# Expert-routed graph convolution with batch norm, then biased attention with normalisation

A Trainium2 kernel in raw Bass, and a series of changes to it. Each change is traced through the code, then its result is given.

The first block multiplies each quad of four graphs by its adjacency into PSUM, keeps the products in `big`, and routes every graph to one of four experts. The tensor engine then forms the expert products from high and low halves, while GpSimd sums z into `z_sums` and the vector engine sums its squares into `psSum`. From these sums it builds `bn` and spreads scale (k = 0) and shift (k = 1) of each expert into `tab`. The second block applies `tab` to z and runs attention and a second normalisation as a software pipeline over quads. Each engine has its own instruction stream, and named semaphores that count finished instructions order the streams.

## The inputs

The reference program's inputs, by name, type and shape:

~~~text
x: float32 [128, 64, 512]
adj: float32 [128, 64, 64]
L0_gnn_router_w: float32 [512, 4]
L0_gnn_router_b: float32 [4]
L0_gnn_expert_w: float32 [4, 512, 512]
L0_gnn_bn_gamma: float32 [4, 512]
L0_gnn_bn_beta: float32 [4, 512]
L1_gnn_Wq: float32 [512, 512]
L1_gnn_Wk: float32 [512, 512]
L1_gnn_Wv: float32 [512, 512]
L1_gnn_Wo: float32 [512, 512]
~~~

## The kernel

This version passes the check below. Parts that the changes do not touch are left out, as marked.

~~~python
from contextlib import ExitStack
import numpy as np
import concourse.bass as bass
from concourse import mybir
from concourse.bass import ds
F32 = mybir.dt.float32
F32R = mybir.dt.float32r
I32 = mybir.dt.int32
ALU = mybir.AluOpType
ACT = mybir.ActivationFunctionType
AX = mybir.AxisListType
P = 128
RING1 = 4
RINGZ = 4
EPS = 1e-5
class Quad:
    def __init__(self, k, i=None, unroll=1):
        self.k, self.i, self.unroll = k, i, unroll
    def __add__(self, n):
        return Quad(self.k + n, self.i, self.unroll)
    def value(self, per_quad, extra=0):
        if self.i is None:
            return per_quad * self.k + extra
        return self.i * (per_quad * self.unroll) + (per_quad * self.k + extra)
# ... lines 25 to 28 left out
    def slot(self, n):
        return self.k % n
    def half(self):
        return Quad(self.k // 2, self.i, self.unroll // 2)
    def before(self, n):
        return self.i is None and self.k < n
def steps(eng, body, first, loop_from, loop_to, last, unroll):
    for s in range(first, loop_from):
        body(Quad(s))
    assert (loop_to - loop_from) % unroll == 0
    if loop_to > loop_from:
        with eng.Fori(0, (loop_to - loop_from) // unroll) as i:
            for u in range(unroll):
                body(Quad(loop_from + u, i, unroll))
    for s in range(loop_to, last + 1):
        body(Quad(s))
def graph_layers(nc, x, adj, adjT, router_w, router_b, expert_w, gammaT, betaT, wqT, wkT, wvT, woT, out):
    B, N, D = x.shape
    E = expert_w.shape[0]
    H = 16
    HD = D // H
    C = D // P
    HC = P // HD
    NQ = B // 4
    SLOTS = B + E
    TILES = SLOTS // 2
    YG = C * N
    BIG = max(B + 1, P + 1) * YG
    SCALE = float(D) ** -0.5
# ... lines 58 to 62 left out
    z_dram = nc.dram_tensor("z_scratch", [B + SLOTS, N, D], F32, kind="Internal").ap()
    z_q = z_dram[0:B].rearrange("(q t g) n d -> q (g n) t d", t=2, g=2)
    outer = ExitStack()
    with outer:
        def sem(name):
            return outer.enter_context(nc.semaphore(name))
        ps = outer.enter_context(nc.psum_tensor("ps", [P, 8, 512], F32))
        def sb(stack, name, shape, dt=F32):
            return stack.enter_context(nc.sbuf_tensor(name, shape, dt))
# ... lines 72 to 95 left out
        def load_zx(sp, q):
            row = ds(q.value(1), 1)
            sp.dma_start(zx[:, 0, :, :], z_q[row].rearrange("a p t d -> (a p) t d")).then_inc(zx_loaded, 16)
            sp.dma_start(zx[:, 1, :, :], x_q[row].rearrange("a p t d -> (a p) t d")).then_inc(zx_loaded, 16)
        with ExitStack() as st:
            x_in = [big[:, (NQ - RING1 + m) * 4 * YG:(NQ - RING1 + m + 1) * 4 * YG].rearrange("p (t d) -> p t d", t=2)
# ... lines 102 to 133 left out
            same = early[0:B, SLOTS:SLOTS + B]
            empty = early[0:1, SLOTS + B:2 * SLOTS + B]
            tile_word = sb(st, "tile_word", [1, TILES], I32)
            place = sb(st, "place", [1, SLOTS], I32)
            tile_expert = sb(st, "tile_expert", [1, TILES], I32)
            inv_count = sb(st, "inv_count", [P, 2, E])
            fold = sb(st, "fold", [P, E])
            bn = sb(st, "bn", [P, 4, C, E])
            psY = [ps[:, 2 * m:2 * m + 2, :].rearrange("p b (c n) -> p (b c) n", c=2) for m in range(4)]
            psZ = [ps[:, t, :] for t in range(2)]
            psRow = ps[:, 2, :]
            psSmall = ps[:, 3, :]
            psSum = ps[:, 4:8, :]
            w_loaded = [sem(f"w_loaded{p}") for p in range(2)]
            w_high = sem("w_high")
            w_low = sem("w_low")
            small_loaded = sem("small_loaded")
# ... lines 151 to 160 left out
            sorted_ = sem("sorted")
            yh_done = sem("yh_done")
            yl_done = sem("yl_done")
            z_done = sem("z_done")
            z_copied = sem("z_copied")
            z_squared = sem("z_squared")
            z_sums_zeroed = sem("z_sums_zeroed")
            square_sums_zeroed = sem("square_sums_zeroed")
            z_summed = sem("z_summed")
            squares_summed = sem("squares_summed")
            z_stored = [sem(f"z_stored{m}") for m in range(RINGZ)]
            zeroed = sem("zeroed")
            raw2_loaded = [sem(f"raw2_loaded{m}") for m in range(4)]
            proj_high = sem("proj_high")
# ... lines 175 to 183 left out
            NJ = TILES // 2
            w_rows = expert_w.rearrange("e (c p) d -> (e c) p d", p=P)
            wh_c, wl_c = (w.rearrange("p e c d -> p (e c) d") for w in (w_h, w_l))
            NW = E * C
            PIECES = min(NW, NQ // 2)
            assert NQ % 4 == 0
            def graph_cols(q, t):
                return big[:, ds(q.value(4 * YG, 2 * t * YG), 2 * YG)].rearrange("p (g c n) -> p c g n", g=2, c=C)
            def keep_y(eng, op, q, t):
                eng.wait_ge(y_done, q.value(2, t + 1))
                src = psY[2 * q.slot(2) + t]
                op(xsum[:, :, ds(q.value(4, 2 * t), 2)], src[:, :, P:P + 2]).then_inc(y_kept[t], 1)
                op(graph_cols(q, t), src[:, :, 0:P].rearrange("p c (g n) -> p c g n", g=2)).then_inc(y_kept[t], 1)
            def act_copy(dst, src):
                return nc.scalar.activation(dst, src, ACT.Copy)
            def with_pieces(keep, split):
                def step(q):
                    keep(q)
                    if q.slot(2) == 1 and (q.i is not None or q.k // 2 < NW):
                        split(q.half())
                return step
            def row(tensor, reg):
                return tensor[:, ds(reg, 1), :].rearrange("p a d -> p (a d)")
            def expert_of(eng, j, t):
                return eng.value_load(tile_expert[0:1, ds(j.value(2, t), 1)], min_val=0, max_val=E - 1)
            def z_slot(j, t):
                return 2 * j.slot(2) + t
            def y_half(g):
                return big[:, ds(g * YG, YG)].rearrange("p (c n) -> p c n", c=C)
            def word_of(eng, j, t):
                return eng.value_load(tile_word[0:1, ds(j.value(2, t), 1)], min_val=0, max_val=B * 257 + (E - 1) * 65536)
            def graphs_in(word):
                return [nc.s_assert_within(g % 256, 0, B, skip_runtime_bounds_check_because="a graph's number or B was packed")
                        for g in (word, word // 256)]
            with nc.Block() as block:
                @block.sync
                def _(sp):
                    def load_x(q):
                        p = q.slot(RING1)
                        sp.dma_start(x_in[p], x_q[ds(q.value(1), 1)].rearrange("a p t d -> (a p) t d")).then_inc(x_loaded[p], 16)
                    def load_adj(q):
                        p = q.slot(RING1)
# ... lines 226 to 242 left out
                    sp.dma_start(rw[:], router_w.rearrange("(c p) e -> p c e", p=P)).then_inc(small_loaded, 16)
                    sp.dma_start(rb[:], router_b.rearrange("(a e) -> a e", a=1).to_broadcast([B, E])).then_inc(small_loaded, 16)
                    sp.dma_start(gT[:], gammaT.rearrange("(c p) e -> p c e", p=P)).then_inc(small_loaded, 16)
                    sp.dma_start(bT[:], betaT.rearrange("(c p) e -> p c e", p=P)).then_inc(small_loaded, 16)
                    def step(q):
                        sp.wait_ge(y_done, q.value(2, 2))
                        load_x(q + RING1)
                        if q.slot(2) == 1:
                            load_adj(q + (RING1 - 1))
                            load_weights(q.half() + 2)
# ... lines 253 to 274 left out
                def _(pool):
                    nc.gpsimd.memset(ident[:], 0.0).then_inc(ids, 1)
                    nc.gpsimd.memset(before, 0.0).then_inc(ids, 1)
                    nc.gpsimd.iota(slot_id_i[:], pattern=[[1, SLOTS]], base=0, channel_multiplier=0).then_inc(ids, 1)
                    nc.gpsimd.iota(graph_id_i[:], pattern=[[0, 1]], base=-B, channel_multiplier=1).then_inc(ids, 1)
                    pool.wait_ge(ids, 4)
                    nc.gpsimd.affine_select(out=ident[:], in_=ident[:], compare_op=ALU.not_equal, fill=1.0,
                                            base=0, pattern=[[-1, P]], channel_multiplier=1).then_inc(ids, 1)
                    nc.gpsimd.affine_select(out=before, in_=before, compare_op=ALU.is_ge, fill=1.0,
                                            base=0, pattern=[[1, B]], channel_multiplier=-1).then_inc(ids, 1)
                    nc.gpsimd.memset(minus_half[:], -0.5).then_inc(ids, 1)
                    pool.wait_ge(w_low, NW)
                    nc.gpsimd.memset(z_sums[:], 0.0).then_inc(z_sums_zeroed, 1)
                    pool.wait_ge(sorted_, 4)
                    pool.wait_ge(z_sums_zeroed, 1)
                    def add_z(j):
                        for t in range(2):
                            e = expert_of(pool, j, t)
                            pool.wait_ge(z_copied, j.value(2, t + 1))
                            if not (j.before(1) and t == 0):
                                pool.wait_ge(z_summed, j.value(2, t))
                            sums = row(z_sums, e)
                            nc.gpsimd.tensor_tensor(sums, sums, zs[:, z_slot(j, t), :], ALU.add).then_inc(z_summed, 1)
                    steps(pool, add_z, 0, 3, NJ, NJ - 1, 2)
                    pool.wait_ge(yl_done, 4 * NJ)
                    pool.wait_ge(yh_done, 4 * NJ)
                    for zeros in kz:
                        nc.gpsimd.memset(zeros, 0.0).then_inc(zeroed, 1)
                    pool.wait_ge(bn_step, 3)
                    pool.wait_ge(ids, 7)
                    nc.gpsimd.tensor_tensor(bn[:, 1, :, :], bn[:, 1, :, :],
                                            minus_half[:].rearrange("p (c e) -> p c e", c=C), ALU.pow).then_inc(bn_root, 1)
                    for zeros in vz:
                        nc.gpsimd.memset(zeros, 0.0).then_inc(zeroed, 1)
                    pool.wait_ge(zeroed, 4)
                @block.scalar
                def _(act):
                    def keep(q):
                        keep_y(act, act_copy, q, 0)
                    def high_part(n):
                        act.wait_ge(w_loaded[n.slot(2)], n.turn(2, 16, 16))
                        act_copy(row(wh_c, n.value(1)), raw[:, n.slot(2), :]).then_inc(w_high, 1)
                    steps(act, with_pieces(keep, high_part), 0, 0, NQ, NQ - 1, 4)
                    for n in range(PIECES, NW):
                        high_part(Quad(n))
                    act.wait_ge(sorted_, 4)
                    act.wait_ge(y_kept[0], 2 * NQ)
                    act.wait_ge(y_kept[1], 2 * NQ)
                    def y_high(j, t):
                        g = graphs_in(word_of(act, j, t))
                        if not j.before(1):
                            act.wait_ge(z_done, j.value(2, t - 1))
                        for h in range(2):
                            act_copy(yh[:, t, :, h * N:(h + 1) * N], y_half(g[h])).then_inc(yh_done, 1)
                    def z_out(j, t):
                        act.wait_ge(z_done, j.value(2, t + 1))
                        if not j.before(2):
                            act.wait_ge(z_stored[z_slot(j, t)], j.turn(2, 32))
                            act.wait_ge(z_summed, j.value(2, t - 3))
                        act_copy(zs[:, z_slot(j, t), :], psZ[t]).then_inc(z_copied, 1)
                        act.wait_ge(z_copied, j.value(2, t + 1))
                        if not (j.before(1) and t == 0):
                            act.wait_ge(squares_summed, j.value(2, t))
                        nc.scalar.activation(square[:], zs[:, z_slot(j, t), :], ACT.Square).then_inc(z_squared, 1)
                    def step(j):
                        for t in range(2):
                            y_high(j, t)
                            if not j.before(1):
                                z_out(j + -1, t)
                    steps(act, step, 0, 3, NJ, NJ - 1, 2)
                    for t in range(2):
                        z_out(Quad(NJ - 1), t)
                    act.wait_ge(squares_summed, TILES)
                    act_copy(square_sums[:, 0:2, :], psSum[:, 0:2, :]).then_inc(sums_set, 1)
                    def proj_high_part(m):
                        act.wait_ge(raw2_loaded[m], 16)
                        act_copy(w_h[:, m, :, :], raw2[:, m, :, :]).then_inc(proj_high, 1)
                    act.wait_ge(z_done, TILES)
                    act.wait_ge(rows_done, 1)
                    act_copy(rows[:, 0, :], ps[:, 0, :]).then_inc(rows_set, 1)
                    for m in range(4):
                        proj_high_part(m)
                    for k in range(2):
                        for e in range(E):
                            act.wait_ge(spread, k * E + e + 1)
                            act_copy(tab[:, k, e, :], ps[:, 4 + (k * E + e) % 4, :]).then_inc(tab_set, 1)
                @block.vector
                def _(dve):
                    nc.vector.memset(aT, 0.0).then_inc(consts1, 1)
                    dve.wait_ge(consts1, 1)
                    for g in range(2):
                        ins = nc.vector.memset(aT[g * N:(g + 1) * N, :, :, P + g:P + g + 1], 1.0)
# ... lines 367 to 381 left out
                    def link(ins):
                        chain[0] += 1
                        ins.then_inc(route, 1)
                        dve.wait_ge(route, chain[0])
                    dve.wait_ge(ids, 7)
                    dve.wait_ge(consts1, 2)
                    dve.wait_ge(small_loaded, 64)
                    nc.vector.tensor_copy(slot_id, slot_id_i[:])
                    nc.vector.tensor_copy(graph_id[:, 0:1], graph_id_i[:])
                    nc.vector.tensor_scalar(graph_id[:, 1:2], graph_id_i[:], 256.0, None, ALU.mult)
                    dve.wait_ge(scored, 1)
                    link(nc.vector.scalar_tensor_tensor(out=score[:], in0=psSmall[0:B, 0:E], scalar=1.0 / N, in1=rb[:],
                                                        op0=ALU.mult, op1=ALU.add))
                    link(nc.vector.tensor_reduce(best[:], score[:], AX.X, ALU.max))
                    link(nc.vector.scalar_tensor_tensor(out=hit[:], in0=score[:], scalar=best[:, 0:1], in1=eid[0:B, 0, :],
                                                        op0=ALU.is_ge, op1=ALU.mult))
                    link(nc.vector.tensor_reduce(ecol[:, 0:1], hit[:], AX.X, ALU.min))
                    nc.vector.tensor_scalar(ecol[:, 1:2], ecol[:, 0:1], float(E), None, ALU.add)
                    nc.vector.tensor_scalar(ecol[:, 2:3], ecol[:, 0:1], float(E), 65536.0, ALU.add, ALU.mult)
                    link(nc.vector.tensor_scalar(onehot[:], eid[0:B, 0, :], ecol[:, 0:1], None, ALU.is_equal))
                    for t in range(2):
                        dve.wait_ge(y_kept[t], 2 * NQ)
                    nc.vector.memset(psSum[:, 0:2, :], 0.0).then_inc(square_sums_zeroed, 1)
                    dve.wait_ge(route_pe, 1)
                    nc.vector.tensor_copy(expert[:], psRow[0:1, 0:B]).then_inc(sorted_, 1)
                    link(nc.vector.scalar_tensor_tensor(out=same, in0=psRow[0:B, 0:B], scalar=ecol[:, 1:2], in1=before,
                                                        op0=ALU.is_equal, op1=ALU.mult))
                    link(nc.vector.tensor_reduce(rank[:, 0:1], same, AX.X, ALU.add))
                    link(nc.vector.tensor_scalar(even_i[:], psRow[0:B, B:B + E], 1.0, None, ALU.add))
# ... lines 411 to 413 left out
                                                        op0=ALU.is_lt, op1=ALU.mult))
                    link(nc.vector.tensor_reduce(rank[:, 1:2], even[:], AX.X, ALU.add))
                    link(nc.vector.tensor_tensor(rank[:, 2:3], rank[:, 0:1], rank[:, 1:2], ALU.add))
                    link(nc.vector.tensor_scalar(slot_of, slot_id[0:B, :], rank[:, 2:3], None, ALU.is_equal))
                    link(nc.vector.tensor_scalar(inv_count[:, 0, :], psRow[:, B:B + E], float(N), 1.0, ALU.mult, ALU.max))
                    link(nc.vector.reciprocal(inv_count[:, 1, :], inv_count[:, 0, :]))
                    nc.vector.tensor_tensor(fold[:], ident[:, 0:P:P // E], inv_count[:, 1, :], ALU.mult)
                    nc.vector.memset(psSum[:, 2:4, :], 0.0).then_inc(square_sums_zeroed, 1)
                    dve.wait_ge(route_pe, 2)
                    nc.vector.tensor_scalar(tile_word[:], psSmall[0:1, SLOTS + TILES:SLOTS + 2 * TILES], float(B * 257), None,
                                            ALU.add).then_inc(sorted_, 1)
                    link(nc.vector.tensor_scalar(empty, slot_id[0:1, :], float(B), None, ALU.add))
                    link(nc.vector.scalar_tensor_tensor(out=empty, in0=psSmall[0:1, 0:SLOTS], scalar=0.0, in1=empty,
                                                        op0=ALU.is_equal, op1=ALU.mult))
                    nc.vector.scalar_tensor_tensor(out=place[:], in0=psSmall[0:1, 0:SLOTS], scalar=float(B), in1=empty,
                                                   op0=ALU.add, op1=ALU.max).then_inc(sorted_, 1)
                    nc.vector.tensor_copy(tile_expert[:], psSmall[0:1, SLOTS:SLOTS + TILES]).then_inc(sorted_, 1)
                    dve.wait_ge(sorted_, 4)
                    dve.wait_ge(square_sums_zeroed, 2)
                    def y_low(j, t):
                        word = word_of(dve, j, t)
                        g = graphs_in(word)
                        for h in range(2):
                            dve.wait_ge(yh_done, j.value(4, 2 * t + h + 1))
                            half = slice(h * N, (h + 1) * N)
                            nc.vector.tensor_tensor(yl[:, t, :, half], y_half(g[h]), yh[:, t, :, half], ALU.subtract).then_inc(yl_done, 1)
                        return word // 65536
                    def add_squares(j, t, e):
# ... lines 442 to 446 left out
                    def step(j):
                        for t in range(2):
                            e = y_low(j, t)
                            if not j.before(1):
                                add_squares(j + -1, t, e)
# ... lines 452 to 454 left out
                    dve.wait_ge(squares_summed, TILES)
                    nc.vector.tensor_copy(square_sums[:, 2:4, :], psSum[:, 2:4, :]).then_inc(sums_set, 1)
                    at = [0]
                    def bn_link(ins):
                        at[0] += 1
                        ins.then_inc(bn_step, 1)
                        dve.wait_ge(bn_step, at[0])
                    def low_part(m):
                        dve.wait_ge(proj_high, m + 1)
                        nc.vector.tensor_tensor(w_l[:, m, :, :], raw2[:, m, :, :], w_h[:, m, :, :], ALU.subtract).then_inc(proj_low, 1)
                    dve.wait_ge(rows_done, 2)
                    nc.vector.tensor_copy(rows[:, 1, :], ps[:, 1, :]).then_inc(rows_set, 1)
                    dve.wait_ge(folded, 1)
                    psF = psSmall[:, 0:C * 2 * E].rearrange("p (c k e) -> p k c e", k=2, e=E)
                    bn_link(nc.vector.tensor_copy(bn[:, 0:2, :, :], psF))
                    bn_link(nc.vector.tensor_tensor(bn[:, 2, :, :], bn[:, 0, :, :], bn[:, 0, :, :], ALU.mult))
                    flat = [bn[:, i, :, :].rearrange("p c e -> p (c e)") for i in range(4)]
                    bn_link(nc.vector.scalar_tensor_tensor(out=flat[1], in0=flat[1], scalar=EPS, in1=flat[2],
                                                           op0=ALU.add, op1=ALU.subtract))
                    low_part(0)
                    dve.wait_ge(bn_root, 1)
# ... lines 476 to 481 left out
                def _(pe):
                    def y_products(q):
# ... lines 484 to 486 left out
                        for t in range(2):
                            if not q.before(2):
                                pe.wait_ge(y_kept[t], q.value(2, -2))
                            for c in range(C):
                                ins = pe.matmul(psY[2 * q.slot(2) + t][:, c, 0:P + 2], x_in[p][:, t, c * P:(c + 1) * P],
# ... lines 492 to 496 left out
                    for t in range(2):
                        pe.wait_ge(y_kept[t], 2 * NQ)
                    pe.wait_ge(small_loaded, 64)
                    for c in range(C):
# ... lines 501 to 506 left out
                    pe.matmul(psRow[:, B:B + E], ones[0:B, :].to_broadcast([B, P]), onehot[:], start=True, stop=True,
                              skip_group_check=True).then_inc(route_pe, 1)
                    pe.wait_ge(route, 14)
                    pe.matmul(psSmall[0:1, 0:SLOTS], graph_id[0:B, 0:1], slot_of, start=True, stop=True, skip_group_check=True)
# ... lines 511 to 517 left out
                    pe.matmul(psSmall[0:1, words + 2:words + TILES], ecol[:, 2:3], slot_of[:, 0:SLOTS - 4:2],
                              start=False, stop=True, skip_group_check=True).then_inc(route_pe, 1)
                    pe.wait_ge(sorted_, 4)
                    pe.wait_ge(w_low, NW)
# ... lines 522 to 533 left out
                    def step(j):
                        products(j, 0)
                        products(j, 1)
# ... lines 537 to 545 left out
                            ins = pe.matmul(ps[part_e, k, :], ones[:].to_broadcast([P, P // E]), sums[:, e, :],
                                            start=True, stop=True, skip_group_check=True)
                        ins.then_inc(rows_done, 1)
                    pe.wait_ge(rows_set, 2)
                    for c in range(C):
                        for k in range(2):
                            n = (c * 2 + k) * E
                            ins = pe.matmul(psSmall[:, n:n + E], rows[:, k, c * P:(c + 1) * P], fold[:],
                                            start=True, stop=True, skip_group_check=True)
                    ins.then_inc(folded, 1)
                    for k in range(2):
                        pe.wait_ge(bn_step, 4 if k == 0 else 6)
                        for e in range(E):
                            n = k * E + e
                            if n >= 4:
                                pe.wait_ge(tab_set, n - 3)
                            for c in range(C):
                                ins = pe.matmul(ps[:, 4 + n % 4, c * P:(c + 1) * P], bn[:, 2 + k, c, e:e + 1].to_broadcast([P, P]),
                                                ident[:], start=True, stop=True, skip_group_check=True)
                            ins.then_inc(spread, 1)
        with ExitStack() as st:
# ... lines 567 to 587 left out
            RING_XT, RING_Q, RING_K, RING_V, RING_OT, RING_O = (1, 2), (3, 4, 5, 6), (7, 8, 9, 10), (11, 13), (12, 15), (14, 0)
            def ring(use):
                return ps[:, use % 4, :]
# ... lines 591 to 607 left out
            k_set = sem("k_set")
            v_set = sem("v_set")
            exp_done = sem("exp_done")
            pT_set = sem("pT_set")
            oTh_done = sem("oTh_done")
            bn_applied = sem("bn_applied")
            bn_first = [sem(f"bn_first{t}") for t in range(2)]
            root1 = sem("root1")
            root2 = sem("root2")
            shifted = sem("shifted")
            relu_res = sem("relu_res")
            stats1 = sem("stats1")
            aggr1 = sem("aggr1")
# ... lines 621 to 633 left out
            stats2 = sem("stats2")
            aggr2 = sem("aggr2")
            var2 = sem("var2")
            out_done = sem("out_done")
            def experts(eng, q, t):
                return [eng.value_load(expert[0:1, ds(q.value(4, 2 * t + g), 1)], min_val=0, max_val=E - 1) for g in range(2)]
            def first_batch_norm(eng, ops, t, e):
                for n, (k, g) in enumerate(((0, 0), (0, 1), (1, 0), (1, 1))):
                    if n:
                        eng.wait_ge(bn_first[t], n)
                    part_g = slice(g * N, (g + 1) * N)
                    zt = zx[part_g, 0, t, :]
                    ins = ops.tensor_tensor(zt, zt, tab[part_g, k, ds(e[g], 1), :].rearrange("p a d -> p (a d)"),
                                            (ALU.mult, ALU.add)[k])
                    if n < 3:
                        ins.then_inc(bn_first[t], 1)
                ins.then_inc(bn_applied, 4)
            def pipeline(eng, body, loop_to=NQ - 1):
                def step(s):
                    body(*(s + n if s.i is not None or 0 <= s.k + n < NQ else None for n in (1, 0, -1, -2)))
                steps(eng, step, -1, 3, loop_to, NQ + 1, 4)
            with nc.Block() as block:
                @block.sync
                def _(sp):
                    def store(q, t):
                        sp.wait_ge(out_done, q.value(2, t + 1))
                        sp.dma_start(out_q[ds(q.value(1), 1), t].rearrange("a p d -> (a p) d"), res[:, t, :]
                                     ).then_inc(out_stored[t], 16)
                    def body(a, b, c, d):
                        if b is not None:
                            if not b.before(1):
                                sp.wait_ge(adj2_done, b.value(1))
                            sp.dma_start(adj_in, adj_q[ds(b.value(1), 1)].rearrange("a p t m -> (a p) t m")
                                         ).then_inc(adj_loaded, 16)
                        if d is not None:
                            store(d, 1)
                        if a is not None and (a.i is not None or a.k + 1 < NQ):
                            sp.wait_ge(relu_res, a.value(2, 2))
                            load_zx(sp, a + 1)
                        if c is not None:
                            store(c, 0)
                    pipeline(sp, body, NQ - 5)
                    for t in range(2):
                        sp.wait_ge(out_stored[t], 16 * NQ)
                @block.gpsimd
                def _(pool):
                    def shift(q, t):
                        if q.i is not None or q.k + 2 < NQ:
                            pool.wait_ge(bn_applied, (q + 2).value(8, 4 * t + 4))
                        pool.wait_ge(max_done, q.value(2, t + 1))
                        pool.wait_ge(absmax_done, q.value(2, t + 1))
                        nc.gpsimd.tensor_tensor(sc[:, t, :, :], sc[:, t, :, :],
                                                mx[:, t, :].unsqueeze(2).to_broadcast([P, H, N]),
                                                ALU.subtract).then_inc(shifted, 1)
                    def batch_norm(q, t):
                        e = experts(pool, q, t)
                        pool.wait_ge(zx_loaded, q.value(32, 32))
                        if q.before(1):
                            first_batch_norm(pool, nc.gpsimd, t, e)
                            return
                        if t == 1 and not q.before(2):
                            pool.wait_ge(shifted, (q + -2).value(2, 1))
                        for k, op in enumerate((ALU.mult, ALU.add)):
                            for g in range(2):
                                rows = slice(g * N, (g + 1) * N)
                                zt = zx[rows, 0, t, :]
                                if k or g:
                                    pool.wait_ge(bn_applied, q.value(8, 4 * t + 2 * k + g))
                                nc.gpsimd.tensor_tensor(zt, zt, tab[rows, k, ds(e[g], 1), :].rearrange("p a d -> p (a d)"),
                                                        op).then_inc(bn_applied, 1)
                    def root(q, t):
                        pool.wait_ge(var2, q.value(2, t + 1))
                        nc.gpsimd.tensor_tensor(rs2[:, t:t + 1], ve2[:, t:t + 1], minus_half[:, 0:1], ALU.pow).then_inc(root2, 1)
                    def body(a, b, c, d):
                        if a is not None:
                            if not a.before(3):
                                pool.wait_ge(root2, (a + -3).value(2, 1))
                            if not a.before(1):
                                pool.wait_ge(root1, a.value(1))
                            batch_norm(a, 0)
                        if c is not None:
                            shift(c, 0)
                        if a is not None and not a.before(1):
                            batch_norm(a, 1)
                        if d is not None:
                            if a is not None:
                                pool.wait_ge(bn_applied, a.value(8, 8))
                            root(d, 1)
                        if c is not None:
                            shift(c, 1)
                        if a is not None:
                            pool.wait_ge(var1, a.value(1, 1))
                            nc.gpsimd.tensor_tensor(rs1, ve1, minus_half[:, 0:2], ALU.pow).then_inc(root1, 1)
                        if c is not None:
                            root(c, 0)
                    pipeline(pool, body)
# ... lines 730 to 773 left out
                    def body(a, b, c, d):
                        if b is not None:
                            transposed(b, 0)
                            transposed(b, 1)
                        if c is not None:
                            exponential(c, 0)
                        if b is not None:
                            for c_ in range(C):
                                q_out(b, c_)
                            k_out(b, 0)
                            k_out(b, 1)
                        if c is not None:
                            probs_out(c, 0)
                            exponential(c, 1)
                        if b is not None:
                            k_out(b, 2)
                            k_out(b, 3)
                            v_out(b, 0)
                        if c is not None:
                            probs_out(c, 1)
                            o_transposed(c, 0)
                        if b is not None:
                            v_out(b, 1)
                        if c is not None:
                            o_transposed(c, 1)
                    pipeline(act, body)
                @block.vector
                def _(dve):
                    nc.vector.memset(waiter, 0.0).then_inc(zeros2, 1)
                    dve.wait_ge(zeros2, 1)
                    def first_layer(a):
                        slot = a.slot(4)
                        for t in range(2):
# ... lines 807 to 809 left out
                            nc.vector.scalar_tensor_tensor(out=x1[:, slot, t, :], in0=zx[:, 0, t, :], scalar=0.0,
                                                           in1=zx[:, 1, t, :], op0=ALU.max, op1=ALU.add).then_inc(relu_res, 1)
                            dve.wait_ge(relu_res, a.value(2, t + 1))
                            nc.vector.bn_stats(st1[:, t, :], x1[:, slot, t, :]).then_inc(stats1, 1)
# ... lines 814 to 829 left out
                    def double_adj(c):
                        dve.wait_ge(adj_loaded, c.value(16, 16))
                        if not c.before(1):
                            dve.wait_ge(biased, c.value(2))
                        nc.vector.tensor_tensor(adj2, adj_in, adj_in, ALU.add).then_inc(adj2_done, 1)
                    def add_bias(c, t):
# ... lines 836 to 841 left out
                        nc.vector.scalar_tensor_tensor(out=sc[:, t, :, :], in0=psS.rearrange("p (h m) -> p h m", m=N), scalar=SCALE,
                                                       in1=adj2[:, t, :].unsqueeze(1).to_broadcast([P, H, N]),
                                                       op0=ALU.mult, op1=ALU.add).then_inc(biased, 1)
                    def maxima(c, t):
                        dve.wait_ge(biased, c.value(2, t + 1))
# ... lines 847 to 850 left out
                        nc.vector.tensor_reduce(amx[:, t, :], sc[:, t, :, :], AX.X, ALU.max,
                                                apply_absolute_value=True).then_inc(absmax_done, 1)
                    def totals(c, t):
                        dve.wait_ge(exp_done, c.value(2, t + 1))
# ... lines 855 to 862 left out
                        nc.vector.scalar_tensor_tensor(out=inv[:, t, :], in0=amx[:, t, :], scalar=0.0, in1=inv[:, t, :],
                                                       op0=ALU.is_gt, op1=ALU.mult).then_inc(inv_done, 1)
                    def normalise(c, t):
                        dve.wait_ge(pv_done, c.value(2, t + 1))
# ... lines 867 to 869 left out
                        for g in range(2):
                            rows = slice(g * N, (g + 1) * N)
                            nc.vector.tensor_tensor(
                                o[rows, t, :].rearrange("p (k j d) -> p k j d", j=2, d=HD),
                                psO[rows, :, g, :].rearrange("p k (j d) -> p k j d", d=HD),
                                inv[rows, t, :].rearrange("p (k j) -> p k j", j=2).unsqueeze(3).to_broadcast([N, H // 2, 2, HD]),
                                ALU.mult).then_inc(o_normed, 1)
                    def o_transposed_low(c, t):
                        dve.wait_ge(oTh_done, c.value(2, t + 1))
# ... lines 879 to 892 left out
                    def second_norm(c, t):
                        dve.wait_ge(root2, c.value(2, t + 1))
                        nc.vector.tensor_scalar(res[:, t, :], res[:, t, :], ag2[:, t, 0:1], rs2[:, t:t + 1],
                                                ALU.subtract, ALU.mult).then_inc(out_done, 1)
                    e = experts(dve, Quad(0), 1)
                    dve.wait_ge(zx_loaded, 32)
                    first_batch_norm(dve, nc.vector, 1, e)
                    def body(a, b, c, d):
                        if c is not None:
                            double_adj(c)
                            add_bias(c, 0)
                        if b is not None:
                            transposed_low(b, 0)
                            transposed_low(b, 1)
                        if c is not None:
                            maxima(c, 0)
                        if d is not None:
                            second_residual(d, 1)
                        if c is not None:
                            add_bias(c, 1)
                            maxima(c, 1)
                            totals(c, 0)
                        if d is not None:
                            second_norm(d, 1)
                        if a is not None:
                            first_layer(a)
                        if c is not None:
                            normalise(c, 0)
                            totals(c, 1)
                        if a is not None:
                            first_norm(a)
                        if c is not None:
                            o_transposed_low(c, 0)
                            normalise(c, 1)
                            second_residual(c, 0)
                            o_transposed_low(c, 1)
                            second_norm(c, 0)
                    pipeline(dve, body)
                @block.tensor
                def _(pe):
# ... lines 933 to 972 left out
                    def values(b, t):
                        pe.wait_ge(k_set, b.value(C, 1 if t == 0 else 3))
                        cols = slice(t * P, (t + 1) * P)
                        split_product(ring(RING_V[t]), lambda i: xTh[:, i, cols], lambda i: xTl[:, i, cols],
# ... lines 977 to 1006 left out
                    def body(a, b, c, d):
                        if c is not None:
                            scores(c, 0)
                        if b is not None:
                            transposes(b, 0)
                            transposes(b, 1)
                        if d is not None:
                            output(d, 1, (oTl_done, d.value(2, 1)))
                        if c is not None:
                            scores(c, 1)
                        if b is not None:
                            pe.wait_ge(xTl_done, b.value(2, 2))
                            if not b.before(2):
                                free = ((oTl_done, b.value(2, -2)), (res_done, b.value(2, -2)))
                            elif not b.before(1):
                                free = ((v_set, 1), (k_set, 2))
                            else:
                                free = ((xTl_done, 1), (xTl_done, 1))
                            free += ((xTl_done, b.value(2, 1)), (xTl_done, b.value(2, 2)))
                            for c_ in range(C):
                                project(b, 0, c_, RING_Q, q_done, *free[c_])
                            for c_ in range(2):
                                project(b, 1, c_, RING_K, k_done, q_set, b.value(C, c_ + 1))
                        if c is not None:
                            prob_transposes(c, 0)
                        if b is not None:
                            for c_ in range(2, C):
                                project(b, 1, c_, RING_K, k_done, q_set, b.value(C, c_ + 1))
                        if c is not None:
                            attend(c, 0)
                        if b is not None:
                            values(b, 0)
                        if c is not None:
                            prob_transposes(c, 1)
                            o_transposes(c, 0, (k_set, b.value(C, 2)) if b is not None else (res_done, c.value(2)))
                        if b is not None:
                            values(b, 1)
                        if c is not None:
                            attend(c, 1)
                            output(c, 0, (k_set, b.value(C, 4)) if b is not None else (res_done, c.value(2, -1)))
                            o_transposes(c, 1, (v_set, b.value(2, 1)) if b is not None else (oTl_done, c.value(2)))
                    pipeline(pe, body)
_IN = ["x", "adj", "adjT", "router_w", "router_b", "expert_w", "gammaT", "betaT", "wqT", "wkT", "wvT", "woT"]
def kernel(x, adj, L0_gnn_router_w, L0_gnn_router_b, L0_gnn_expert_w, L0_gnn_bn_gamma, L0_gnn_bn_beta,
# ... lines 1051 to 1061 left out
    for name in _IN:
        a = np.ascontiguousarray(laid_out[name])
        arrays[f"in_{name}"] = a
        args.append(nc.dram_tensor(f"in_{name}", a.shape, mybir.dt.from_np(a.dtype), kind="ExternalInput").ap())
    args.append(nc.dram_tensor("out_0", x.shape, F32, kind="ExternalOutput").ap())
# ... lines 1067 to 1070 left out
~~~

## The check

Each version is built for the chip and then run in the instruction-level simulator with its race detector on. The run must end, and the outputs must be finite and agree with the reference within bounds. A version can fail by a data race (a PSUM bank conflict among them), a semaphore race, a deadlock, NaN or inf, wrong values, a read of memory that it has not written, or a refusal by the build. The simulator fills memory that was never written with NaN and refuses most reads of bytes that still belong to an earlier tile.

## Change 1, to the kernel above

~~~diff
--- before.py
+++ after.py
@@ -298,13 +298,12 @@
                     steps(pool, add_z, 0, 3, NJ, NJ - 1, 2)
                     pool.wait_ge(yl_done, 4 * NJ)
                     pool.wait_ge(yh_done, 4 * NJ)
-                    for zeros in kz:
-                        nc.gpsimd.memset(zeros, 0.0).then_inc(zeroed, 1)
+                    nc.gpsimd.memset(kz[0], 0.0).then_inc(zeroed, 1)
                     pool.wait_ge(bn_step, 3)
                     pool.wait_ge(ids, 7)
                     nc.gpsimd.tensor_tensor(bn[:, 1, :, :], bn[:, 1, :, :],
                                             minus_half[:].rearrange("p (c e) -> p c e", c=C), ALU.pow).then_inc(bn_root, 1)
-                    for zeros in vz:
+                    for zeros in (kz[1], *vz):
                         nc.gpsimd.memset(zeros, 0.0).then_inc(zeroed, 1)
                     pool.wait_ge(zeroed, 4)
                 @block.scalar
~~~

The change moves the memset of `kz[1]` from before GpSimd's wait on `bn_step` to after the `ALU.pow` that raises `bn_root`, ahead of the memsets of `vz`. Two things are to be checked: whether the bytes of `kz[1]` are free at the later point and zero before their first reader, and whether `zeroed` still reaches 4.

GpSimd passes `pool.wait_ge(yl_done, 4 * NJ)` and `pool.wait_ge(yh_done, 4 * NJ)` ahead of both places. Between the places its stream holds two waits and one `ALU.pow` on `bn[:, 1, :, :]`. In the kernel above, the zeros of `kz[1]` are written at the earlier place and must survive until attention, so no engine stores other data there in between, and none can still want the old bytes. They are idle at the later place too. The other limit is `pool.wait_ge(zeroed, 4)`. GpSimd's `first_batch_norm` of quad 0 follows that wait in its stream, and `x1`, the input of attention, is formed from the `zx` it normalises. The zeros are therefore in place before any key exists.

The increments of `zeroed` are one for `kz[0]`, one for `kz[1]` and two for `vz`, which makes 4. The waits in front of the moved memset ask for `bn_step` 3 and `ids` 7. The vector engine raises `bn_step` to 3 before its own `dve.wait_ge(bn_root, 1)`, and `bn_root` is raised ahead of the memset, so the count completes.

Verdict: it passes the check.

Result: the version passed the check.

## Change 2, to the kernel above

~~~diff
--- before.py
+++ after.py
@@ -137,10 +137,10 @@
             place = sb(st, "place", [1, SLOTS], I32)
             tile_expert = sb(st, "tile_expert", [1, TILES], I32)
             inv_count = sb(st, "inv_count", [P, 2, E])
-            fold = sb(st, "fold", [P, E])
             bn = sb(st, "bn", [P, 4, C, E])
             psY = [ps[:, 2 * m:2 * m + 2, :].rearrange("p b (c n) -> p (b c) n", c=2) for m in range(4)]
             psZ = [ps[:, t, :] for t in range(2)]
+            psT1 = [ps[:, 2 + k, :].rearrange("p (c e r) -> p c e r", c=C, e=E) for k in range(2)]
             psRow = ps[:, 2, :]
             psSmall = ps[:, 3, :]
             psSum = ps[:, 4:8, :]
@@ -417,7 +417,6 @@
                     link(nc.vector.tensor_scalar(slot_of, slot_id[0:B, :], rank[:, 2:3], None, ALU.is_equal))
                     link(nc.vector.tensor_scalar(inv_count[:, 0, :], psRow[:, B:B + E], float(N), 1.0, ALU.mult, ALU.max))
                     link(nc.vector.reciprocal(inv_count[:, 1, :], inv_count[:, 0, :]))
-                    nc.vector.tensor_tensor(fold[:], ident[:, 0:P:P // E], inv_count[:, 1, :], ALU.mult)
                     nc.vector.memset(psSum[:, 2:4, :], 0.0).then_inc(square_sums_zeroed, 1)
                     dve.wait_ge(route_pe, 2)
                     nc.vector.tensor_scalar(tile_word[:], psSmall[0:1, SLOTS + TILES:SLOTS + 2 * TILES], float(B * 257), None,
@@ -465,8 +464,9 @@
                     dve.wait_ge(rows_done, 2)
                     nc.vector.tensor_copy(rows[:, 1, :], ps[:, 1, :]).then_inc(rows_set, 1)
                     dve.wait_ge(folded, 1)
-                    psF = psSmall[:, 0:C * 2 * E].rearrange("p (c k e) -> p k c e", k=2, e=E)
-                    bn_link(nc.vector.tensor_copy(bn[:, 0:2, :, :], psF))
+                    by_expert = inv_count[:, 1, :].unsqueeze(1).to_broadcast([P, C, E])
+                    nc.vector.tensor_tensor(bn[:, 0, :, :], psT1[0][:, :, :, 0], by_expert, ALU.mult)
+                    bn_link(nc.vector.tensor_tensor(bn[:, 1, :, :], psT1[1][:, :, :, 0], by_expert, ALU.mult))
                     bn_link(nc.vector.tensor_tensor(bn[:, 2, :, :], bn[:, 0, :, :], bn[:, 0, :, :], ALU.mult))
                     flat = [bn[:, i, :, :].rearrange("p c e -> p (c e)") for i in range(4)]
                     bn_link(nc.vector.scalar_tensor_tensor(out=flat[1], in0=flat[1], scalar=EPS, in1=flat[2],
@@ -549,9 +549,8 @@
                     pe.wait_ge(rows_set, 2)
                     for c in range(C):
                         for k in range(2):
-                            n = (c * 2 + k) * E
-                            ins = pe.matmul(psSmall[:, n:n + E], rows[:, k, c * P:(c + 1) * P], fold[:],
-                                            start=True, stop=True, skip_group_check=True)
+                            ins = pe.transpose(psT1[k][:, c, :, :].rearrange("p e r -> p (e r)"), rows[:, k, c * P:(c + 1) * P],
+                                               ident[:])
                     ins.then_inc(folded, 1)
                     for k in range(2):
                         pe.wait_ge(bn_step, 4 if k == 0 else 6)
@@ -637,17 +636,16 @@
             out_done = sem("out_done")
             def experts(eng, q, t):
                 return [eng.value_load(expert[0:1, ds(q.value(4, 2 * t + g), 1)], min_val=0, max_val=E - 1) for g in range(2)]
-            def first_batch_norm(eng, ops, t, e):
-                for n, (k, g) in enumerate(((0, 0), (0, 1), (1, 0), (1, 1))):
+            def first_batch_norm(eng, ops, graphs, steps_done):
+                todo = [(k, *graph) for graph in graphs for k in range(2)]
+                for n, (k, t, g, e) in enumerate(todo):
                     if n:
-                        eng.wait_ge(bn_first[t], n)
-                    part_g = slice(g * N, (g + 1) * N)
-                    zt = zx[part_g, 0, t, :]
-                    ins = ops.tensor_tensor(zt, zt, tab[part_g, k, ds(e[g], 1), :].rearrange("p a d -> p (a d)"),
+                        eng.wait_ge(steps_done, n)
+                    half = slice(g * N, (g + 1) * N)
+                    zt = zx[half, 0, t, :]
+                    ins = ops.tensor_tensor(zt, zt, tab[half, k, ds(e, 1), :].rearrange("p a d -> p (a d)"),
                                             (ALU.mult, ALU.add)[k])
-                    if n < 3:
-                        ins.then_inc(bn_first[t], 1)
-                ins.then_inc(bn_applied, 4)
+                    ins.then_inc(*((steps_done, 1) if n + 1 < len(todo) else (bn_applied, len(todo))))
             def pipeline(eng, body, loop_to=NQ - 1):
                 def step(s):
                     body(*(s + n if s.i is not None or 0 <= s.k + n < NQ else None for n in (1, 0, -1, -2)))
@@ -689,7 +687,7 @@
                         e = experts(pool, q, t)
                         pool.wait_ge(zx_loaded, q.value(32, 32))
                         if q.before(1):
-                            first_batch_norm(pool, nc.gpsimd, t, e)
+                            first_batch_norm(pool, nc.gpsimd, [(0, g, e[g]) for g in range(2)], bn_first[0])
                             return
                         if t == 1 and not q.before(2):
                             pool.wait_ge(shifted, (q + -2).value(2, 1))
@@ -896,7 +894,7 @@
                                                 ALU.subtract, ALU.mult).then_inc(out_done, 1)
                     e = experts(dve, Quad(0), 1)
                     dve.wait_ge(zx_loaded, 32)
-                    first_batch_norm(dve, nc.vector, 1, e)
+                    first_batch_norm(dve, nc.vector, [(1, g, e[g]) for g in range(2)], bn_first[1])
                     def body(a, b, c, d):
                         if c is not None:
                             double_adj(c)
~~~

The change replaces the `fold` matmuls by transposes of `rows` into `psT1`, scales by `inv_count` on the vector engine, and has `first_batch_norm` go graph by graph. Two things are to be checked: whether column 0 of each expert's block in `psT1` times `inv_count` is the value `fold` gave, and whether `first_batch_norm` orders each add after its multiply and raises `bn_applied` by 4 at the end.

`ones[:].to_broadcast([P, P // E])` gives each expert 32 equal partitions, so `rows[32e + r]` is the same for every r. `fold` picked partition 32e and scaled it by `inv_count[32e, 1, e]`. The transposes put `rows[32e + r, k, c * P + d]` at `psT1[k][d, c, e, r]`, and column r = 0 is that same element. `inv_count` comes from counts broadcast to all 128 partitions, so its value on partition d is equal. Banks 2 and 3 were last read by routing, before `sorted_` reached 4. The Trainium skill's page "PSUM — Partial Sum Buffer" allows four transposes in one bank, since none accumulates, and says that matmuls complete in program order, so `folded` covers all eight. One linked product keeps `bn_step` at 1, and the unlinked one stands before it in the same queue, as the unlinked write of `ecol[:, 1:2]` stands before the linked `onehot` in the kernel above.

`todo` is multiply, add for graph 0, then multiply, add for graph 1. Step n waits for `steps_done` at n, which the n steps before it raise, so every add follows its multiply. The fourth step adds `len(todo)` = 4 to `bn_applied`. GpSimd calls it for t = 0 only and the vector engine for t = 1, which gives the 8 that quad 1 counts from.

Verdict: it passes the check.

Result: the version passed the check.

## Change 3, on top of change 2

~~~diff
--- before.py
+++ after.py
@@ -141,6 +141,7 @@
             psY = [ps[:, 2 * m:2 * m + 2, :].rearrange("p b (c n) -> p (b c) n", c=2) for m in range(4)]
             psZ = [ps[:, t, :] for t in range(2)]
             psT1 = [ps[:, 2 + k, :].rearrange("p (c e r) -> p c e r", c=C, e=E) for k in range(2)]
+            psTab = [ps[:, bank, :] for bank in (4, 5, 6, 7, 0, 1)]
             psRow = ps[:, 2, :]
             psSmall = ps[:, 3, :]
             psSum = ps[:, 4:8, :]
@@ -298,13 +299,12 @@
                     steps(pool, add_z, 0, 3, NJ, NJ - 1, 2)
                     pool.wait_ge(yl_done, 4 * NJ)
                     pool.wait_ge(yh_done, 4 * NJ)
-                    for zeros in kz:
-                        nc.gpsimd.memset(zeros, 0.0).then_inc(zeroed, 1)
+                    nc.gpsimd.memset(kz[0], 0.0).then_inc(zeroed, 1)
                     pool.wait_ge(bn_step, 3)
                     pool.wait_ge(ids, 7)
                     nc.gpsimd.tensor_tensor(bn[:, 1, :, :], bn[:, 1, :, :],
                                             minus_half[:].rearrange("p (c e) -> p c e", c=C), ALU.pow).then_inc(bn_root, 1)
-                    for zeros in vz:
+                    for zeros in (kz[1], *vz):
                         nc.gpsimd.memset(zeros, 0.0).then_inc(zeroed, 1)
                     pool.wait_ge(zeroed, 4)
                 @block.scalar
@@ -357,7 +357,7 @@
                     for k in range(2):
                         for e in range(E):
                             act.wait_ge(spread, k * E + e + 1)
-                            act_copy(tab[:, k, e, :], ps[:, 4 + (k * E + e) % 4, :]).then_inc(tab_set, 1)
+                            act_copy(tab[:, k, e, :], psTab[(k * E + e) % 6]).then_inc(tab_set, 1)
                 @block.vector
                 def _(dve):
                     nc.vector.memset(aT, 0.0).then_inc(consts1, 1)
~~~

The change has the scalar engine copy `tab` out of a six-bank list, `psTab`, and moves the memset of `kz[1]` to after the increment of `bn_root`. Two things are to be checked: whether `kz[1]` is free and zeroed in time at its later place, and whether each bank read through `psTab` is the one that the matmuls counted by `spread` filled for that table.

GpSimd's waits for `yl_done` and `yh_done` at `4 * NJ` stand before both places of the `kz[1]` memset. It still adds 1 to `zeroed`, so `kz[0]`, `kz[1]` and the two of `vz` make 4 ahead of `pool.wait_ge(zeroed, 4)`, and GpSimd's batch norm of quad 0, which attention needs, comes after that wait. This part holds.

The tensor engine still writes table n = k * E + e to `ps[:, 4 + n % 4, ...]`, while the scalar engine reads `psTab[n % 6]` from banks (4, 5, 6, 7, 0, 1). For n = 0 to 3 both name banks 4 to 7. For n = 4 the writer uses bank 4 and the reader bank 0; for n = 5 it is 5 against 1, for n = 6 it is 6 against 4, for n = 7 it is 7 against 5.

With four experts, n = 4 to 7 are the shifts, k = 1. Experts 0 and 1 receive the raw sums that `ps[part_e, k, :]` left in banks 0 and 1; experts 2 and 3 receive the shifts of experts 0 and 1. All these bytes are finite and their writes are counted by `rows_done` or `spread`, so the kernel ends and every graph adds a wrong shift.

Verdict: it gives wrong values.

Result: the version gave wrong values.

~~~text
output 0 (128, 64, 512): relative error 9.390e-01 (under 2e-2 is asked for); farthest at (77, 2, 422): -2.2351064682006836 for 5.866868019104004
~~~

## Change 4, on top of change 2

~~~diff
--- before.py
+++ after.py
@@ -464,9 +464,8 @@
                     dve.wait_ge(rows_done, 2)
                     nc.vector.tensor_copy(rows[:, 1, :], ps[:, 1, :]).then_inc(rows_set, 1)
                     dve.wait_ge(folded, 1)
-                    by_expert = inv_count[:, 1, :].unsqueeze(1).to_broadcast([P, C, E])
-                    nc.vector.tensor_tensor(bn[:, 0, :, :], psT1[0][:, :, :, 0], by_expert, ALU.mult)
-                    bn_link(nc.vector.tensor_tensor(bn[:, 1, :, :], psT1[1][:, :, :, 0], by_expert, ALU.mult))
+                    psF = psSmall[:, 0:C * 2 * E].rearrange("p (c k e) -> p k c e", k=2, e=E)
+                    bn_link(nc.vector.tensor_copy(bn[:, 0:2, :, :], psF))
                     bn_link(nc.vector.tensor_tensor(bn[:, 2, :, :], bn[:, 0, :, :], bn[:, 0, :, :], ALU.mult))
                     flat = [bn[:, i, :, :].rearrange("p c e -> p (c e)") for i in range(4)]
                     bn_link(nc.vector.scalar_tensor_tensor(out=flat[1], in0=flat[1], scalar=EPS, in1=flat[2],
@@ -610,7 +609,7 @@
             pT_set = sem("pT_set")
             oTh_done = sem("oTh_done")
             bn_applied = sem("bn_applied")
-            bn_first = [sem(f"bn_first{t}") for t in range(2)]
+            bn_first = [sem(f"bn_first{n}") for n in range(2)]
             root1 = sem("root1")
             root2 = sem("root2")
             shifted = sem("shifted")
~~~

The change fills `bn[:, 0:2, :, :]` by one copy from `psF`, a view of `psSmall`, in place of two products of `psT1` and `inv_count`, and renames a comprehension variable for `bn_first`. Two things are to be checked: whether `psF` addresses the per-expert means once `folded` reaches 1, and whether `bn_step` keeps the counts that GpSimd and the tensor engine wait for.

In the version it starts from, the transposes put `rows[32e + r, k, c * P + d]` at `psT1[k][d, c, e, r]`, with k = 1 in bank 3. `psSmall` is that bank, and `psF` takes its first C * 2 * E = 32 columns. The index r also runs over 32, so all of them are c = 0, e = 0. The 32 partitions of one expert in `rows` are equal, so every element of `psF` on partition d is one number S: the sum of squares of channel d for expert 0, not divided by any count. `psF` reads these as c, k, e and so finds no mean and no other expert.

The single linked copy raises `bn_step` to 1, as one linked product did, and the next two links make the 3 that GpSimd waits for. The rename in `bn_first` alters no semaphore.

So nothing stalls. `bn[:, 0]` and `bn[:, 1]` both hold S, and `flat[1]` becomes S + EPS - S², which is negative for S above about 1. S adds the squares of all 64 nodes of every graph sent to expert 0. GpSimd's `ALU.pow` with -0.5 on these negative numbers writes NaN into `bn[:, 1, :, :]`.

Verdict: it produces NaN or inf.

Result: the version produced NaN or inf.

~~~text
NonfiniteError: bn has 2048 nan elements, 100%
~~~
